# A change to a kernel

A Trainium2 kernel in Tile. Each change is traced through the code before it is run; then its result is given, and at the end why.

## The inputs

The reference program's inputs, by name, type and shape:

~~~text
x: float32 [2, 1024, 256]
ctx_1024: float32 [2, 64, 256]
mask_BxSxS2_bk1: bool [2, 1024, 64]
L0_attn_w_q: float32 [16, 256, 64]
L0_attn_w_k: float32 [16, 256, 64]
L0_attn_w_v: float32 [16, 256, 64]
L0_attn_w_o: float32 [1024, 256]
L0_xattn_W_kv: float32 [256, 512]
L0_xattn_b_kv: float32 [512]
L0_xattn_W_q: float32 [256, 256]
L0_xattn_b_q: float32 [256]
L0_xattn_W1: float32 [256, 1024]
L0_xattn_b1: float32 [1024]
L0_xattn_W2: float32 [1024, 256]
L0_xattn_b2: float32 [256]
L0_ffn_Wr: float32 [256, 8]
L0_ffn_br: float32 [8]
L0_ffn_W1: float32 [8, 256, 1024]
L0_ffn_b1: float32 [8, 1024]
L0_ffn_W2: float32 [8, 1024, 256]
L0_ffn_b2: float32 [8, 256]
L1_attn_W_qkv: float32 [256, 768]
L1_attn_b_qkv: float32 [768]
L1_attn_W_proj: float32 [256, 256]
L1_attn_b_proj: float32 [256]
L1_xattn_wq: float32 [256, 256]
L1_xattn_wk: float32 [256, 256]
L1_xattn_wv: float32 [256, 256]
L1_xattn_wo: float32 [256, 256]
L1_ffn_clip_x: float32 [1]
L1_ffn_clip_down: float32 [1]
L1_ffn_w_gate: float32 [704, 256]
L1_ffn_w_up: float32 [704, 256]
L1_ffn_w_down: float32 [256, 704]
~~~

## The kernel

This version passes the check below. Parts that the changes do not touch are left out, as marked.

~~~python
from contextlib import ExitStack
import concourse.bass as bass
import concourse.tile as tile
from concourse import mybir, bass_isa
from concourse.masks import make_identity
from concourse._compat import with_exitstack
F32 = mybir.dt.float32
BF16 = mybir.dt.bfloat16
U8 = mybir.dt.uint8
AF = mybir.ActivationFunctionType
ALU = mybir.AluOpType
AX = mybir.AxisListType
P = 128
B, S, D = 2, 1024, 256
T = B * S
NG = 4
GT = T // NG
SK = 64
E = 8
EPS = 1e-5
QMAX = 127.0
MAGIC = 12582912.0
R_XK, R_XQ, R_XB1, R_MB1, R_LQ, R_LK = 0, 2, 4, 12, 76, 80
class Decoder:
    def __init__(self, ctx, tc, t):
        self.ctx, self.tc, self.nc, self.t = ctx, tc, tc.nc, t
        self.n_evac = 0
        pool = lambda name, bufs, **kw: ctx.enter_context(tc.tile_pool(name=name, bufs=bufs, **kw))
        self.const = pool("const", 1)
        self.wp = pool("weights", 4)
        self.xp = pool("x", 6)
        self.rp = pool("r", 4)
        self.sm = pool("small", 4)
        self.ps_s = pool("ps_s", 2, space=bass.MemoryType.PSUM)
        self.ps_t = pool("ps_t", 3, space=bass.MemoryType.PSUM)
        self.ps_a = pool("ps_a", 1, space=bass.MemoryType.PSUM)
    def wide(self):
        return self.ps_s.tile([P, 2, 512], F32, tag="s", name="wide")
    def bank(self):
        return self.ps_t.tile([P, 512], F32, tag="t", name="bank")
    def acc(self):
        return self.ps_a.tile([P, 512], F32, tag="a", name="acc")
    def evac(self, out, in_, scale=None):
        nc = self.nc
        self.n_evac += 1
        if self.n_evac % 2:
            if scale is None:
                nc.vector.tensor_copy(out, in_)
            else:
                nc.vector.tensor_scalar(out, in_, scale, None, ALU.mult)
        elif scale is None:
            nc.scalar.copy(out, in_)
        else:
            nc.scalar.activation(out, in_, AF.Copy, scale=scale)
    def weight(self, src, parts, cols):
        w = self.wp.tile([P, 2048], F32, tag="w", name="w")
        v = w[:, : parts * cols].rearrange("p (a c) -> p a c", a=parts)
        if src is not None:
            self.nc.sync.dma_start(v, src)
        return v
    def setup(self):
        nc, t, const = self.nc, self.t, self.const
        self.ident = const.tile([P, P], F32, name="ident")
        make_identity(nc, self.ident)
        self.identb = const.tile([P, P], BF16, name="identb")
        nc.vector.tensor_copy(self.identb, self.ident)
        self.nhalf = const.tile([P, 4], F32, name="nhalf")
        nc.gpsimd.memset(self.nhalf, -0.5)
        self.x = []
        for g in range(NG):
            xg = self.xp.tile([P, 4, D], F32, tag="x", name="xg")
            b, h = divmod(g, 2)
            nc.sync.dma_start(
                xg, t["x"][b, h * GT : (h + 1) * GT, :].rearrange("(i p) d -> p i d", p=P)
            )
            self.x.append(xg)
        rows = const.tile([P, P], F32, name="rows")
        nc.gpsimd.memset(rows, 0.0)
        q = nc.scalar
        q.dma_start(rows[R_XK : R_XK + 2, :], t["L0_xattn_b_kv"][0:D].rearrange("(r c) -> r c", c=P))
        q.dma_start(rows[R_XQ : R_XQ + 2, :], t["L0_xattn_b_q"].rearrange("(r c) -> r c", c=P))
        q.dma_start(rows[R_XB1 : R_XB1 + 8, :], t["L0_xattn_b1"].rearrange("(r c) -> r c", c=P))
        q.dma_start(rows[R_MB1 : R_MB1 + 64, :], t["L0_ffn_b1"].rearrange("e (r c) -> (e r) c", c=P))
        for r, lo in ((R_LQ, 0), (R_LK, D)):
            q.dma_start(
                rows[r : r + 4, :].rearrange("g (j i) -> g j i", i=32)[:, :, 0:16],
                t["L1_attn_b_qkv"][lo : lo + D].rearrange("(g j i) -> g j i", g=4, i=16),
            )
        ps = self.bank()
        nc.tensor.transpose(ps[:, 0:P], rows, self.ident)
        self.cols = const.tile([P, P], F32, name="cols")
        nc.vector.tensor_copy(self.cols, ps[:, 0:P])
        def row(name, src, n):
            r = const.tile([P, n], F32, name=name)
            q.dma_start(r, src.partition_broadcast(P))
            return r
        self.xbv = row("xbv", t["L0_xattn_b_kv"][D : 2 * D], D)
        self.xb2 = row("xb2", t["L0_xattn_b2"], D)
        self.br = row("br", t["L0_ffn_br"], E)
        self.lbv = row("lbv", t["L1_attn_b_qkv"][2 * D : 3 * D], D)
        self.lbp = row("lbp", t["L1_attn_b_proj"], D)
        self.clip = const.tile([P, 2], F32, name="clip")
        q.dma_start(self.clip[:, 0:1], t["L1_ffn_clip_x"].partition_broadcast(P))
        q.dma_start(self.clip[:, 1:2], t["L1_ffn_clip_down"].partition_broadcast(P))
        self.mb2 = const.tile([E, D], F32, name="mb2")
        q.dma_start(self.mb2, t["L0_ffn_b2"])
        ctxn = const.tile([P, D], F32, name="ctxn")
        q.dma_start(ctxn, t["ctx_1024"].rearrange("b s d -> (b s) d"))
        ps = self.bank()
        for c in range(2):
            nc.tensor.transpose(ps[:, c * P : (c + 1) * P], ctxn[:, c * P : (c + 1) * P], self.ident)
        self.ctxT = const.tile([P, 2, P], F32, name="ctxT")
        nc.vector.tensor_copy(self.ctxT.rearrange("p a c -> p (a c)"), ps[:, 0 : 2 * P])
    def transposed(self, xg):
        nc = self.nc
        xT = self.xp.tile([P, 2, GT], F32, tag="xT", name="xT")
        for c in range(2):
            ps = self.bank()
            for i in range(4):
                nc.tensor.transpose(
                    ps[:, i * P : (i + 1) * P], xg[:, i, c * P : (c + 1) * P], self.ident
                )
            self.evac(xT[:, c, :], ps)
        return xT
    def layernorm(self, r):
        nc = self.nc
        mv = self.sm.tile([P, 4, 2], F32, tag="mv", name="mv")
        for i in range(4):
            st = self.sm.tile([P, 6], F32, tag="st", name="st")
            nc.vector.bn_stats(st, r[:, i, :])
            nc.vector.bn_aggr(mv[:, i, :], st)
        ve = self.sm.tile([P, 4], F32, tag="ve", name="ve")
        nc.vector.tensor_scalar(ve, mv[:, :, 1], EPS, None, ALU.add)
        rstd = self.sm.tile([P, 4], F32, tag="rstd", name="rstd")
        nc.gpsimd.tensor_tensor(rstd, ve, self.nhalf, ALU.pow)
        x = self.xp.tile([P, 4, D], F32, tag="x", name="xg")
        for i in range(4):
            nc.vector.tensor_scalar(
                x[:, i, :], r[:, i, :], mv[:, i, 0:1], rstd[:, i : i + 1], ALU.subtract, ALU.mult
            )
        return x
    def attention(self, b, pools, G, hp, wq, wk, wv, xT, scale, bq=None, bk=None, bv=None):
        nc = self.nc
        st = P // hp
        ptp, pp, qkp, vp, aop = pools
        aoT = aop.tile([P, G, S], F32, tag="aoT", name="aoT")
        units = []
        for g in range(G):
            for qb in range(4):
                for j in range(0, hp, 2):
                    units.append((g, qb, j))
        made = {}
        def project(g):
            cols = slice(g * P, (g + 1) * P)
            out = []
            for w, bias, by in ((wq, bq, scale), (wk, bk, None)):
                d = qkp.tile([P, S], F32, tag="qk", name="qk")
                ps = self.wide()
                for blk in range(2):
                    for c in range(2):
                        nc.tensor.matmul(
                            ps[:, blk, :], lhsT=w[:, c, cols], rhs=xT[2 * b + blk][:, c, :],
                            start=c == 0, stop=c == 1,
                        )
                flat = ps.rearrange("p a c -> p (a c)")
                if bias is None:
                    self.evac(d, flat, by)
                else:
                    nc.vector.tensor_scalar(
                        d, flat, self.cols[:, bias + g : bias + g + 1], by or 1.0, ALU.add, ALU.mult
                    )
                out.append(d)
            v = vp.tile([P, 8, P], F32, tag="v", name="v")
            ps = self.wide().rearrange("p a (k c) -> p (a k) c", c=P)
            for kt in range(8):
                for c in range(2):
                    nc.tensor.matmul(
                        ps[:, kt, :],
                        lhsT=xT[2 * b + kt // 4][:, c, (kt % 4) * P : (kt % 4 + 1) * P],
                        rhs=wv[:, c, cols], start=c == 0, stop=c == 1,
                    )
            if bv is None:
                self.evac(v, ps)
            else:
                nc.vector.tensor_tensor(
                    v, ps, bv[:, cols].unsqueeze(1).to_broadcast([P, 8, P]), ALU.add
                )
            return (*out, v)
        def softmax(unit, qt):
            g, qb, j = unit
            qT, kT, _ = made[g]
            q0 = qb * 256 + qt * P
            sc = [self.wide(), self.wide()]
            for kb in range(2):
                for h in range(2):
                    rows = slice((j + h) * st, (j + h + 1) * st)
                    nc.tensor.matmul(
                        sc[h][:, kb, :], lhsT=qT[rows, q0 : q0 + P],
                        rhs=kT[rows, kb * 512 : (kb + 1) * 512], start=True, stop=True,
                    )
            out = []
            for h in range(2):
                nm = self.sm.tile([P, 1], F32, tag="nm", name="nm")
                nc.vector.tensor_reduce(nm, sc[h], AX.XY, ALU.max, negate=True)
                p = pp.tile([P, S], F32, tag="p", name="p")
                sum_ = self.sm.tile([P, 1], F32, tag="sum", name="sum")
                nc.scalar.activation(
                    p, sc[h].rearrange("p a c -> p (a c)"), AF.Exp, bias=nm, accum_out=sum_
                )
                rs = self.sm.tile([P, 1], F32, tag="rs", name="rs")
# ... lines 211 to 213 left out
            return out
        def turn(p, pT, qt):
            for half in range(2):
                ps = self.bank()
                for k in range(4):
                    kt = half * 4 + k
                    nc.tensor.transpose(
                        ps[:, k * P : (k + 1) * P], p[:, kt * P : (kt + 1) * P], self.ident
                    )
                self.evac(
                    pT[:, half * 4 : half * 4 + 4, qt * P : (qt + 1) * P],
                    ps.rearrange("p (k q) -> p k q", q=P),
                )
        state = {}
        def finish(unit, qt, probs):
            g, qb, j = unit
            if qt == 0:
                state["pT"] = [ptp.tile([P, 8, 256], F32, tag="pT", name="pT") for _ in range(2)]
# ... lines 232 to 247 left out
        steps = [(u, qt) for u in units for qt in range(2)]
        made[0] = project(0)
        last = None
        for n, (u, qt) in enumerate(steps):
# ... lines 252 to 258 left out
        return aoT
    def projected(self, aT, wo, nchunk, i0):
        ps = self.acc().rearrange("p (i d) -> p i d", i=2)
        for i in range(2):
            for c in range(nchunk):
                self.nc.tensor.matmul(
                    ps[:, i, :], lhsT=aT[:, c, (i0 + i) * P : (i0 + i + 1) * P], rhs=wo[:, c, :],
                    start=c == 0, stop=c == nchunk - 1,
                )
        return ps
    def after_attention(self, b, aoT, wo, G, residual):
        for h in range(2):
            g = 2 * b + h
            r = self.rp.tile([P, 4, D], F32, tag="r", name="r")
            for i in range(0, 4, 2):
                ps = self.projected(aoT, wo, G, h * 4 + i)
                residual(g, i, r[:, i : i + 2, :], ps)
            self.x[g] = self.layernorm(r)
    def attention_pools(self, s):
        return [
            s.enter_context(self.tc.tile_pool(name=n, bufs=k))
            for n, k in (("pT", 3), ("p", 3), ("qk", 4), ("v", 2), ("aoT", 1))
        ]
    def l0_attn(self):
        nc, t = self.nc, self.t
        xT = [self.transposed(x) for x in self.x]
# ... lines 285 to 293 left out
        wo = self.weight(t["L0_attn_w_o"].rearrange("(g p) d -> p g d", p=P), 8, D)
        def residual(g, i, r, ps):
            nc.vector.scalar_tensor_tensor(
                r.rearrange("p i d -> p (i d)"),
                self.x[g][:, i : i + 2, :].rearrange("p i d -> p (i d)"), 2.0,
                ps.rearrange("p i d -> p (i d)"), ALU.mult, ALU.add,
            )
        nxT = [None] * NG
# ... lines 302 to 308 left out
        self.xT = nxT
    def l0_xattn(self):
# ... lines 311 to 315 left out
        with ExitStack() as s:
            one = s.enter_context(self.tc.tile_pool(name="xa1", bufs=1))
            two = s.enter_context(self.tc.tile_pool(name="xa2", bufs=2))
            kT = one.tile([P, 2, P], F32, name="xkT")
            v = one.tile([SK, B, D], F32, name="xv")
# ... lines 321 to 344 left out
            for g in range(NG):
                b = g // 2
                xT = self.xT[g]
                xb = self.rp.tile([P, 4, D], F32, tag="r", name="r")
# ... lines 349 to 351 left out
                qT = two.tile([P, 2, GT], F32, name="xqT")
# ... lines 353 to 371 left out
                nm = self.sm.tile([P, 4], F32, tag="nm4", name="nm4")
                nc.vector.tensor_reduce(nm, sc, AX.X, ALU.max, negate=True)
                p = two.tile(wide4, F32, name="xp")
                nc.vector.tensor_tensor(p, sc, nm.unsqueeze(2).to_broadcast(wide4), ALU.add)
                nc.scalar.activation(p, p, AF.Exp)
                sum_ = self.sm.tile([P, 4], F32, tag="sum4", name="sum4")
                nc.vector.tensor_reduce(sum_, p, AX.X, ALU.add)
                rs = self.sm.tile([P, 4], F32, tag="rs4", name="rs4")
# ... lines 380 to 384 left out
                pT = two.tile([SK, GT], F32, name="xpT")
# ... lines 386 to 391 left out
                oT = two.tile([P, 2, GT], F32, name="xoT")
                self.evac(oT, ps)
                hT = two.tile([P, 8, GT], F32, name="xhT")
# ... lines 395 to 407 left out
                for i in range(0, 4, 2):
                    ps = self.projected(hT, w2, 8, i)
                    nc.vector.tensor_tensor(xb[:, i : i + 2, :], ps, xb[:, i : i + 2, :], ALU.add)
                self.x[g] = self.layernorm(xb)
                nxT.append(self.transposed(self.x[g]))
            self.xT = nxT
    def entmax(self, pool):
        nc, t = self.nc, self.t
        NT = T // P
        full = [P, NT, E]
        wr = pool.tile([P, 2, E], F32, name="wr")
        nc.sync.dma_start(wr, t["L0_ffn_Wr"].rearrange("(c p) e -> p c e", p=P))
        ps = self.acc()[:, 0 : NT * E].rearrange("p (n e) -> p n e", e=E)
        for n in range(NT):
            for c in range(2):
                nc.tensor.matmul(
                    ps[:, n, :], lhsT=self.xT[n // 4][:, c, (n % 4) * P : (n % 4 + 1) * P],
                    rhs=wr[:, c, :], start=c == 0, stop=c == 1,
                )
        xs = pool.tile(full, F32, name="xs")
        nc.vector.tensor_tensor(xs, ps, self.br.unsqueeze(1).to_broadcast(full), ALU.add)
        nc.vector.tensor_scalar(xs, xs, 0.5, None, ALU.mult)
        small = lambda name: pool.tile([P, NT], F32, name=name)
        mx, lo, dm, tau, f_lo, sum_, pr = map(small, ("mx", "lo", "dm", "tau", "flo", "esum", "pr"))
        u = pool.tile(full, F32, name="u")
        p = pool.tile(full, F32, name="gates")
        def power(at):
            nc.vector.tensor_tensor(u, xs, at.unsqueeze(2).to_broadcast(full), ALU.subtract)
            nc.vector.scalar_tensor_tensor(p, u, 0.0, u, ALU.max, ALU.mult)
            nc.vector.tensor_reduce(sum_, p, AX.X, ALU.add)
        nc.vector.tensor_reduce(mx, xs, AX.X, ALU.max)
        nc.vector.tensor_scalar(lo, mx, -1.0, None, ALU.add)
        nc.vector.tensor_scalar(dm, mx, -((1.0 / E) ** 0.5), None, ALU.add)
        nc.vector.tensor_tensor(dm, dm, lo, ALU.subtract)
        power(lo)
        nc.vector.tensor_scalar(f_lo, sum_, -1.0, None, ALU.add)
        for _ in range(25):
            nc.vector.tensor_scalar(dm, dm, 0.5, None, ALU.mult)
            nc.vector.tensor_tensor(tau, lo, dm, ALU.add)
            power(tau)
            nc.vector.scalar_tensor_tensor(pr, sum_, -1.0, f_lo, ALU.add, ALU.mult)
            nc.vector.scalar_tensor_tensor(pr, pr, 0.0, dm, ALU.is_ge, ALU.mult)
            nc.vector.tensor_tensor(lo, lo, pr, ALU.add)
        nc.vector.reciprocal(sum_, sum_)
        nc.vector.tensor_tensor(u, p, sum_.unsqueeze(2).to_broadcast(full), ALU.mult)
        nc.vector.scalar_tensor_tensor(p, u, 1e-9, u, ALU.is_gt, ALU.mult)
        return p
    def l0_ffn(self):
        nc, t = self.nc, self.t
        with ExitStack() as s:
            one = s.enter_context(self.tc.tile_pool(name="moe1", bufs=1))
            two = s.enter_context(self.tc.tile_pool(name="moe2", bufs=3))
            gates = self.entmax(one)
            accs = []
            def begin():
                gT = one.tile([E, T], F32, name="gT")
                for h in range(4):
                    ps = self.bank()
                    for i in range(4):
                        nc.tensor.transpose(
                            ps[0:E, i * P : (i + 1) * P], gates[:, h * 4 + i, :], self.ident
                        )
                    self.evac(gT[:, h * GT : (h + 1) * GT], ps[0:E, :])
                for g in range(NG):
                    a = self.rp.tile([P, 4, D], F32, tag="r", name="r")
                    for i in range(0, 4, 2):
                        ps = self.acc().rearrange("p (i d) -> p i d", i=2)
                        for k in range(2):
                            n = g * 4 + i + k
                            nc.tensor.matmul(
                                ps[:, k, :], lhsT=gT[:, n * P : (n + 1) * P], rhs=self.mb2,
                                start=True, stop=True,
                            )
                        nc.vector.tensor_tensor(
                            a[:, i : i + 2, :], ps, self.x[g][:, i : i + 2, :], ALU.add
                        )
                    accs.append(a)
            def hidden(e, g, w1):
                hT = two.tile([P, 8, GT], F32, name="mhT")
                for f in range(0, 8, 2):
                    ps = self.wide()
                    for k in range(2):
                        for c in range(2):
                            nc.tensor.matmul(
                                ps[:, k, :], lhsT=w1[:, c, (f + k) * P : (f + k + 1) * P],
                                rhs=self.xT[g][:, c, :], start=c == 0, stop=c == 1,
                            )
                    for k in range(2):
                        col = R_MB1 + e * 8 + f + k
                        bias = self.cols[:, col : col + 1]
                        if f == 0 and k == 0:
                            nc.vector.tensor_scalar(
                                hT[:, f + k, :], ps[:, k, :], bias, 0.0, ALU.add, ALU.max
                            )
                        else:
                            nc.scalar.activation(hT[:, f + k, :], ps[:, k, :], AF.Relu, bias=bias)
                return hT
            def gather(e, g, hT, w2):
                if not accs:
                    begin()
                for i in range(0, 4, 2):
                    ps = self.projected(hT, w2, 8, i)
                    for k in range(2):
                        a = accs[g][:, i + k, :]
                        nc.vector.scalar_tensor_tensor(
                            a, ps[:, k, :], gates[:, g * 4 + i + k, e : e + 1], a, ALU.mult, ALU.add
                        )
            last = None
            for e in range(E):
                w1 = self.weight(t["L0_ffn_W1"][e].rearrange("(c p) f -> p c f", p=P), 2, 4 * D)
                w2 = self.weight(t["L0_ffn_W2"][e].rearrange("(f p) d -> p f d", p=P), 8, D)
                for g in range(NG):
                    hT = hidden(e, g, w1)
                    if last is not None:
                        gather(*last)
                    last = (e, g, hT, w2)
            gather(*last)
            for g in range(NG):
                self.x[g] = self.layernorm(accs[g])
            self.xT = [self.transposed(x) for x in self.x]
    def l1_attn(self):
        nc, t = self.nc, self.t
        wqkv = self.weight(t["L1_attn_W_qkv"].rearrange("(c p) o -> p c o", p=P), 2, 3 * D)
        with ExitStack() as s:
            one = s.enter_context(self.tc.tile_pool(name="la1", bufs=1))
            pools = self.attention_pools(s)
            w = []
            for k in range(3):
                v = self.weight(None, 2, 512)
                nc.gpsimd.memset(v, 0.0)
                nc.gpsimd.tensor_copy(
                    v.rearrange("p c (h i) -> p c h i", i=32)[:, :, :, 0:16],
                    wqkv[:, :, k * D : (k + 1) * D].rearrange("p c (h i) -> p c h i", i=16),
                )
                w.append(v)
            bv = one.tile([P, 512], F32, name="lbvp")
            nc.gpsimd.memset(bv, 0.0)
            nc.gpsimd.tensor_copy(
                bv.rearrange("p (h i) -> p h i", i=32)[:, :, 0:16],
                self.lbv.rearrange("p (h i) -> p h i", i=16),
            )
            wo = one.tile([P, 4, D], F32, name="lwo")
            nc.gpsimd.memset(wo, 0.0)
            for j in range(4):
                nc.sync.dma_start(
                    wo[32 * j : 32 * j + 16, :, :],
                    t["L1_attn_W_proj"].rearrange("(g j i) d -> j i g d", g=4, j=4)[j],
                )
            def residual(g, i, r, ps):
                nc.gpsimd.tensor_tensor(
                    r, self.x[g][:, i : i + 2, :],
                    self.lbp.unsqueeze(1).to_broadcast([P, 2, D]), ALU.add,
                )
                nc.vector.tensor_tensor(r, ps, r, ALU.add)
            nxT = [None] * NG
            for b in range(B):
                aoT = self.attention(b, pools, 4, 4, *w, self.xT, 0.25, R_LQ, R_LK, bv)
                self.after_attention(b, aoT, wo, 4, residual)
                for g in (2 * b, 2 * b + 1):
                    nxT[g] = self.transposed(self.x[g])
            self.xT = nxT
    def l1_xattn(self):
        nc, t = self.nc, self.t
        H = 16
        with ExitStack() as s:
            one = s.enter_context(self.tc.tile_pool(name="lx1", bufs=1))
            two = s.enter_context(self.tc.tile_pool(name="lx2", bufs=2))
            mask = one.tile([P, T // P, SK], U8, name="mask")
            nc.sync.dma_start(
                mask, t["mask_BxSxS2_bk1"].rearrange("b (n p) k -> p (b n) k", p=P)
            )
            keep = one.tile([P, T // P, SK], U8, name="keep")
            nc.vector.tensor_scalar(keep, mask, 0.0, None, ALU.is_equal)
            wT = []
            for name in ("wq", "wk", "wv", "wo"):
                w = two.tile([P, 2, D], F32, name="lxw")
                nc.sync.dma_start(w, t["L1_xattn_" + name].rearrange("(o p) d -> p o d", p=P))
                ps = self.bank()
                for d in range(2):
                    for o in range(2):
                        k = 2 * d + o
                        nc.tensor.transpose(
                            ps[:, k * P : (k + 1) * P], w[:, o, d * P : (d + 1) * P], self.ident
                        )
                v = one.tile([P, 2, D], F32, name=f"lx{name}T")
                self.evac(v.rearrange("p a c -> p (a c)"), ps)
                wT.append(v)
            wqT, wkT, wvT, woT = wT
            ofhead = one.tile([P, 8], F32, name="ofhead")
            nc.vector.tensor_reduce(
                ofhead, self.ident.rearrange("p (h i) -> p h i", i=16), AX.X, ALU.add
            )
            ps = self.bank()
            for m in range(2):
                for c in range(2):
# ... lines 603 to 606 left out
            kT = one.tile([P, 2, P], F32, name="lxkT")
            self.evac(kT.rearrange("p a c -> p (a c)"), ps[:, 0 : 2 * P])
            kblk = one.tile([P, B, 2, 8, SK], F32, name="kblk")
            blk = [P, 8, SK]
            for b in range(B):
                for m in range(2):
                    nc.vector.tensor_tensor(
                        kblk[:, b, m],
                        kT[:, m, b * SK : (b + 1) * SK].unsqueeze(1).to_broadcast(blk),
                        ofhead.unsqueeze(2).to_broadcast(blk), ALU.mult,
                    )
            twice = one.tile([P, 2, B, 2, SK], F32, name="twice")
            for k in range(2):
                nc.vector.tensor_copy(
                    twice[:, :, :, k, :], self.ctxT.rearrange("p c (b k) -> p c b k", b=B)
                )
            ps = self.bank()
            for b in range(B):
                for c in range(2):
# ... lines 626 to 630 left out
            vblk = one.tile([P, B, H, 16], F32, name="vblk")
            nc.gpsimd.memset(vblk, 0.0)
            for k in range(2):
                rows = slice(k * SK, (k + 1) * SK)
                for b in range(B):
                    nc.vector.tensor_copy(
                        vblk[rows, b].rearrange("p (m k) i -> p m k i", k=2)[:, :, k, :],
                        ps[rows, b * D : (b + 1) * D].rearrange("p (m k i) -> p m k i", k=2, i=16)[:, :, k, :],
                    )
            wide = [P, H, SK]
            for g in range(NG):
                b = g // 2
                xT = self.xT[g]
                qT = two.tile([P, 2, GT], F32, name="lxqT")
                ps = self.wide()
                for m in range(2):
                    for c in range(2):
                        nc.tensor.matmul(
                            ps[:, m, :], lhsT=wqT[:, c, m * P : (m + 1) * P], rhs=xT[:, c, :],
                            start=c == 0, stop=c == 1,
                        )
                self.evac(qT, ps, 0.25)
                pT = two.tile([P, 8, GT], F32, name="lxpT")
                for i in range(4):
                    p = two.tile(wide, F32, name="lxp", bufs=3)
                    nc.gpsimd.memset(p, -1e10)
                    ps = self.wide()
                    for m in range(2):
                        nc.tensor.matmul(
                            ps[:, m, :], lhsT=qT[:, m, i * P : (i + 1) * P],
                            rhs=kblk[:, b, m].rearrange("p h k -> p (h k)"), start=True, stop=True,
                        )
                    nc.vector.copy_predicated(
                        p, keep[:, g * 4 + i, :].unsqueeze(1).to_broadcast(wide),
                        ps.rearrange("p m (h k) -> p (m h) k", k=SK),
                    )
                    nm = self.sm.tile([P, H], F32, tag="nmh", name="nmh")
                    nc.vector.tensor_reduce(nm, p, AX.X, ALU.max, negate=True)
                    nc.vector.tensor_tensor(p, p, nm.unsqueeze(2).to_broadcast(wide), ALU.add)
                    nc.scalar.activation(p, p, AF.Exp)
                    sum_ = self.sm.tile([P, H], F32, tag="sumh", name="sumh")
                    nc.vector.tensor_reduce(sum_, p, AX.X, ALU.add)
                    rs = self.sm.tile([P, H], F32, tag="rsh", name="rsh")
                    nc.vector.reciprocal(rs, sum_)
                    nc.gpsimd.tensor_tensor(p, p, rs.unsqueeze(2).to_broadcast(wide), ALU.mult)
                    for half in range(2):
                        tp = self.bank()
                        for k in range(4):
                            m = half * 4 + k
                            nc.tensor.transpose(
                                tp[:, k * P : (k + 1) * P],
                                p[:, 2 * m : 2 * m + 2, :].rearrange("p h k -> p (h k)"), self.ident,
                            )
                        self.evac(
                            pT[:, half * 4 : half * 4 + 4, i * P : (i + 1) * P],
                            tp.rearrange("p (k q) -> p k q", q=P),
                        )
                aoT = two.tile([P, 2, GT], F32, name="lxaoT")
# ... lines 689 to 698 left out
                r = self.rp.tile([P, 4, D], F32, tag="r", name="r")
# ... lines 700 to 705 left out
    def rounded(self, out, v, by, tail):
        nc = self.nc
        nc.vector.tensor_scalar(v, v, by, QMAX, ALU.mult, ALU.min)
        nc.vector.tensor_scalar(v, v, -QMAX - 1.0, MAGIC, ALU.max, ALU.add)
        tail.tensor_scalar(out, v, -MAGIC, 1.0, ALU.add, ALU.mult)
    def l1_ffn(self, out):
        nc, t = self.nc, self.t
        I = 704
        NI = 6
        last = I - 5 * P
        with ExitStack() as s:
            one = s.enter_context(self.tc.tile_pool(name="lf1", bufs=1))
            prep = s.enter_context(ExitStack())
            two = prep.enter_context(self.tc.tile_pool(name="lf2", bufs=2))
            sig = one.tile([P, 2], F32, name="sig")
            nc.scalar.activation(sig, self.clip, AF.Sigmoid)
            def scales(w, n):
                sc = one.tile([P, 2, n], F32, name=f"sc{len(made)}")
                nc.vector.tensor_reduce(sc[:, 0, :], w, AX.X, ALU.max, apply_absolute_value=True)
                nc.vector.tensor_scalar(sc[:, 0, :], sc[:, 0, :], 1.0 / QMAX, None, ALU.mult)
                nc.vector.reciprocal(sc[:, 1, :], sc[:, 0, :])
                return sc[:, 0, :], sc[:, 1, :]
            made = []
            for name in ("w_gate", "w_up"):
                w = two.tile([P, NI, D], F32, name="fw")
# ... lines 731 to 735 left out
                wq = two.tile([P, NI, D], BF16, name="fwq")
                for c in range(NI):
                    self.rounded(wq[:, c, :], w[:, c, :], rc[:, c : c + 1], nc.vector)
                wT = one.tile([P, 2, NI * P], BF16, name=f"{name}T")
                for d in range(2):
                    ps = self.ps_t.tile([P, 1024], BF16, tag="t", name="bankb")
# ... lines 742 to 748 left out
            w = two.tile([P, 2, I], F32, name="fwd")
            nc.sync.dma_start(w, t["L1_ffn_w_down"].rearrange("(c p) i -> p c i", p=P))
            sd, rc = scales(w, 2)
            wq = two.tile([P, 2, I], BF16, name="fwdq")
            for c in range(2):
                self.rounded(wq[:, c, :], w[:, c, :], rc[:, c : c + 1], nc.vector)
            wdT = one.tile([P, NI, D], BF16, name="wdT")
            for c in range(NI):
                n = P if c < NI - 1 else last
                ps = self.ps_t.tile([P, 1024], BF16, tag="t", name="bankb")
# ... lines 759 to 763 left out
            ones = one.tile([P, P], F32, name="ones")
            nc.gpsimd.memset(ones, 1.0)
            ps = self.bank()
            for d in range(2):
                dg = two.tile([P, P], F32, name="dg")
# ... lines 769 to 772 left out
            srow = one.tile([P, D], F32, name="srow")
            self.evac(srow, ps[:, 0:D])
            prep.close()
            def whole_scale(parts, k, name):
                sc = one.tile([P, 4], F32, name=name)
                nc.vector.tensor_reduce(sc[:, 0:1], parts, AX.X, ALU.max)
                nc.gpsimd.partition_all_reduce(sc[:, 1:2], sc[:, 0:1], P, bass_isa.ReduceOp.max)
                nc.vector.tensor_scalar(
                    sc[:, 2:3], sc[:, 1:2], sig[:, k : k + 1], 1.0 / QMAX, ALU.mult, ALU.mult
                )
                nc.vector.reciprocal(sc[:, 3:4], sc[:, 2:3])
                return sc[:, 2:3], sc[:, 3:4]
            xm = one.tile([P, NG], F32, name="xm")
# ... lines 786 to 792 left out
            big = s.enter_context(self.tc.tile_pool(name="lf3", bufs=1))
            two = s.enter_context(self.tc.tile_pool(name="lf4", bufs=2))
            h = big.tile([P, NI, T], F32, name="h")
            hm = one.tile([P, NI * NG], F32, name="hm")
            nc.gpsimd.memset(hm, 0.0)
            for g in range(NG):
                v = two.tile([P, 4, D], F32, name="xv")
                nc.vector.tensor_scalar(v, self.x[g], rx, QMAX, ALU.mult, ALU.min)
                nc.vector.tensor_scalar(v, v, -QMAX - 1.0, MAGIC, ALU.max, ALU.add)
                xq = two.tile([P, 4, D], BF16, name="xq")
                nc.gpsimd.tensor_scalar(xq, v, -MAGIC, 1.0, ALU.add, ALU.mult)
                xqT = two.tile([P, 2, GT], BF16, name="xqT")
                for c in range(2):
                    ps = self.ps_t.tile([P, 1024], BF16, tag="t", name="bankb")
# ... lines 807 to 811 left out
                for c in range(NI):
# ... lines 813 to 820 left out
                    sl = two.tile([P, GT], F32, name="sl")
# ... lines 822 to 834 left out
            for g in range(NG):
                hq = two.tile([P, NI, GT], BF16, name="hq")
# ... lines 837 to 841 left out
                r = self.rp.tile([P, 4, D], F32, tag="r", name="r")
# ... lines 843 to 857 left out
    def store(self, out, g, x):
        b, h = divmod(g, 2)
        self.nc.sync.dma_start(
            out[b, h * GT : (h + 1) * GT, :].rearrange("(i p) d -> p i d", p=P), x
        )
@with_exitstack
def kernel_body(ctx: ExitStack, tc: tile.TileContext, t, out):
    d = Decoder(ctx, tc, t)
    d.setup()
    d.l0_attn()
    d.l0_xattn()
    d.l0_ffn()
    d.l1_attn()
    d.l1_xattn()
    d.l1_ffn(out)
_INS = [
# ... lines 874 to 882 left out
def kernel(**inputs):
# ... lines 884 to 888 left out
    for name in _INS:
        a = np.ascontiguousarray(inputs[name])
        arrays[f"in_{name}"] = a
        t[name] = nc.dram_tensor(
            f"in_{name}", a.shape, mybir.dt.from_np(a.dtype), kind="ExternalInput"
        ).ap()
    out = nc.dram_tensor("out_0", (B, S, D), F32, kind="ExternalOutput").ap()
# ... lines 896 to 900 left out
~~~

## The check

Each version is built for the chip and then run in the instruction-level simulator with its race detector on. The run must end, and the outputs must be finite and agree with the reference within bounds. A version can fail by a data race, a semaphore race, a deadlock, NaN or inf, wrong values, a read of memory that it has not written, or a refusal by the build. The simulator fills memory that was never written with NaN and refuses most reads of bytes that still belong to an earlier tile. Tile gives a tile its slot at its first write; tiles of one tag take their slots in the order in which the code first writes them, while other ready work may be reordered; a deadlock over slots is found when the kernel is built.

## Change 1, to the kernel above

~~~diff
--- before.py
+++ after.py
@@ -7,6 +7,7 @@
 F32 = mybir.dt.float32
 BF16 = mybir.dt.bfloat16
 U8 = mybir.dt.uint8
+F32R = mybir.dt.float32r
 AF = mybir.ActivationFunctionType
 ALU = mybir.AluOpType
 AX = mybir.AxisListType
@@ -20,7 +21,7 @@
 EPS = 1e-5
 QMAX = 127.0
 MAGIC = 12582912.0
-R_XK, R_XQ, R_XB1, R_MB1, R_LQ, R_LK = 0, 2, 4, 12, 76, 80
+R_XK, R_XQ, R_XB1, R_MB1, R_LQ, R_LK = 0, 2, 4, 12, 76, 78
 class Decoder:
     def __init__(self, ctx, tc, t):
         self.ctx, self.tc, self.nc, self.t = ctx, tc, tc.nc, t
@@ -83,8 +84,7 @@
         q.dma_start(rows[R_MB1 : R_MB1 + 64, :], t["L0_ffn_b1"].rearrange("e (r c) -> (e r) c", c=P))
         for r, lo in ((R_LQ, 0), (R_LK, D)):
             q.dma_start(
-                rows[r : r + 4, :].rearrange("g (j i) -> g j i", i=32)[:, :, 0:16],
-                t["L1_attn_b_qkv"][lo : lo + D].rearrange("(g j i) -> g j i", g=4, i=16),
+                rows[r : r + 2, :], t["L1_attn_b_qkv"][lo : lo + D].rearrange("(r c) -> r c", c=P)
             )
         ps = self.bank()
         nc.tensor.transpose(ps[:, 0:P], rows, self.ident)
@@ -527,44 +527,221 @@
             self.xT = [self.transposed(x) for x in self.x]
     def l1_attn(self):
         nc, t = self.nc, self.t
-        wqkv = self.weight(t["L1_attn_W_qkv"].rearrange("(c p) o -> p c o", p=P), 2, 3 * D)
+        w = self.weight(t["L1_attn_W_qkv"].rearrange("(c p) o -> p c o", p=P), 2, 3 * D)
+        wo = self.weight(t["L1_attn_W_proj"].rearrange("(c p) o -> p c o", p=P), 2, D)
         with ExitStack() as s:
-            one = s.enter_context(self.tc.tile_pool(name="la1", bufs=1))
-            pools = self.attention_pools(s)
-            w = []
-            for k in range(3):
-                v = self.weight(None, 2, 512)
-                nc.gpsimd.memset(v, 0.0)
-                nc.gpsimd.tensor_copy(
-                    v.rearrange("p c (h i) -> p c h i", i=32)[:, :, :, 0:16],
-                    wqkv[:, :, k * D : (k + 1) * D].rearrange("p c (h i) -> p c h i", i=16),
-                )
-                w.append(v)
-            bv = one.tile([P, 512], F32, name="lbvp")
-            nc.gpsimd.memset(bv, 0.0)
-            nc.gpsimd.tensor_copy(
-                bv.rearrange("p (h i) -> p h i", i=32)[:, :, 0:16],
-                self.lbv.rearrange("p (h i) -> p h i", i=16),
+            pool = lambda n, k: s.enter_context(self.tc.tile_pool(name=n, bufs=k))
+            one, qkp, stp, ptp, rawp = pool("la1", 1), pool("qk", 1), pool("st", 2), pool("pT", 8), pool("raw", 2)
+            eye = one.tile([P, 32], F32, name="eye32")
+            nc.vector.tensor_reduce(
+                eye, self.ident.rearrange("p (j c) -> p c j", c=32), AX.X, ALU.add
             )
-            wo = one.tile([P, 4, D], F32, name="lwo")
-            nc.gpsimd.memset(wo, 0.0)
-            for j in range(4):
-                nc.sync.dma_start(
-                    wo[32 * j : 32 * j + 16, :, :],
-                    t["L1_attn_W_proj"].rearrange("(g j i) d -> j i g d", g=4, j=4)[j],
-                )
-            def residual(g, i, r, ps):
-                nc.gpsimd.tensor_tensor(
-                    r, self.x[g][:, i : i + 2, :],
-                    self.lbp.unsqueeze(1).to_broadcast([P, 2, D]), ALU.add,
-                )
-                nc.vector.tensor_tensor(r, ps, r, ALU.add)
+            sel = {}
+            for name, at in (("qh", (0, 2)), ("ql", (1, 3)), ("kh", (0, 1)), ("kl", (2, 3))):
+                f = one.tile([P, P], F32, name=f"sel_{name}")
+                nc.gpsimd.memset(f, 0.0)
+                for k in at:
+                    nc.gpsimd.tensor_copy(
+                        f.rearrange("p (a k i) -> p a k i", a=2, k=4)[:, :, k, :],
+                        eye.rearrange("p (a i) -> p a i", a=2),
+                    )
+                sel[name] = one.tile([P, P], F32R, name=f"selr_{name}")
+                nc.vector.tensor_copy(sel[name], f)
+            ones = one.tile([P, P], F32R, name="onesr")
+            f = one.tile([P, P], F32, name="onesf")
+            nc.gpsimd.memset(f, 1.0)
+            nc.vector.tensor_copy(ones, f)
+            cz = []
+            for k in range(2):
+                z = one.tile([P, 4, 2, 64], F32, name=f"cz{k}")
+                nc.gpsimd.memset(z, 0.0)
+                cz.append(z)
+            def project(b, m):
+                parts = {}
+                for name, lo, bias in (("q", 0, R_LQ), ("k", D, R_LK)):
+                    ps = self.wide()
+                    for blk in range(2):
+                        for c in range(2):
+                            nc.tensor.matmul(
+                                ps[:, blk, :], lhsT=w[:, c, lo + m * P : lo + (m + 1) * P],
+                                rhs=self.xT[2 * b + blk][:, c, :], start=c == 0, stop=c == 1,
+                            )
+                    flat = ps.rearrange("p a c -> p (a c)")
+                    col = self.cols[:, bias + m : bias + m + 1]
+                    hi = qkp.tile([P, S], F32R, name=f"{name}h")
+                    nc.scalar.activation(hi, flat, AF.Identity, bias=col)
+                    rest = qkp.tile([P, S], F32R, name=f"{name}l")
+                    nc.vector.scalar_tensor_tensor(
+                        rest, flat, col, hi.bitcast(F32), ALU.add, ALU.subtract
+                    )
+                    parts[name + "h"], parts[name + "l"] = hi, rest
+                return parts
+            def values(b):
+                v = qkp.tile([P, 8, 288], F32, name="v")
+                nc.gpsimd.memset(v, 1.0)
+                heads = v[:, :, 0:272].rearrange("p k (h i) -> p k h i", i=17)
+                for k in range(0, 8, 4):
+                    ps = self.wide()
+                    for kt in range(k, k + 4):
+                        o = ps.rearrange("p a (i c) -> p (a i) c", c=D)[:, kt - k, :]
+                        for c in range(2):
+                            nc.tensor.matmul(
+                                o, lhsT=self.xT[2 * b + kt // 4][:, c, (kt % 4) * P : (kt % 4 + 1) * P],
+                                rhs=w[:, c, 2 * D : 3 * D], start=c == 0, stop=c == 1,
+                            )
+                    for kt in range(k, k + 4):
+                        o = ps.rearrange("p a (i c) -> p (a i) c", c=D)[:, kt - k, :]
+                        nc.vector.tensor_tensor(
+                            heads[:, kt, :, 0:16], o.rearrange("p (h i) -> p h i", i=16),
+                            self.lbv.rearrange("p (h i) -> p h i", i=16), ALU.add,
+                        )
+                return v
+            def stacks(parts, jp):
+                j = jp % 4
+                rows = slice(32 * j, 32 * j + 32)
+                out = []
+                for name in ("q", "k"):
+                    ps = self.wide()
+                    for blk in range(2):
+                        for k, half in enumerate("hl"):
+                            nc.tensor.matmul(
+                                ps[:, blk, :], lhsT=sel[name + half][rows, :],
+                                rhs=parts[name + half][rows, blk * 512 : (blk + 1) * 512],
+                                start=k == 0, stop=k == 1,
+                            )
+                    st = stp.tile([P, S], F32R, tag=name, name=f"{name}st", bufs=3)
+                    self.evac(st, ps.rearrange("p a c -> p (a c)"))
+                    out.append(st)
+                return out
+            state = {}
+            def maxima(qk, qb, qt):
+                qst, kst = qk
+                if qt == 0:
+                    state["nm"] = self.sm.tile([P, 4, 2], F32, tag="nm8", name="nm8")
+                q0 = qb * 512 + qt * P
+                sc = [self.wide(), self.wide()]
+                for kb in range(2):
+                    for a in range(2):
+                        rows = slice(64 * a, 64 * a + 64)
+                        nc.tensor.matmul(
+                            sc[a][:, kb, :], lhsT=qst[rows, q0 : q0 + P],
+                            rhs=kst[rows, kb * 512 : (kb + 1) * 512], start=True, stop=True,
+                        )
+                for a in range(2):
+                    nc.vector.tensor_reduce(
+                        state["nm"][:, qt, a : a + 1], sc[a], AX.XY, ALU.max, negate=True
+                    )
+            def shifts(n):
+                nm, z = state["nm"], cz[n % 2]
+                hi = self.sm.tile([P, 4, 2], F32R, tag="nmh", name="nmh")
+                nc.vector.tensor_copy(hi, nm)
+                nc.vector.tensor_copy(z[:, :, :, 0], hi.bitcast(F32))
+                nc.vector.tensor_tensor(z[:, :, :, 1], nm, hi.bitcast(F32), ALU.subtract)
+                ps = self.bank()
+                for qt in range(4):
+                    nc.tensor.transpose(
+                        ps[:, qt * P : (qt + 1) * P], z[:, qt].rearrange("p a c -> p (a c)"), self.ident
+                    )
+                c = stp.tile([P, 512], F32R, tag="c", name="c")
+                self.evac(c, ps)
+                return c
+            def weights(qk, qb, c, kt, pT):
+                qst, kst = qk
+                ps = [self.bank(), self.bank()]
+                for a in range(2):
+                    rows = slice(64 * a, 64 * a + 64)
+                    nc.tensor.matmul(
+                        ps[a], lhsT=kst[rows, kt * P : (kt + 1) * P],
+                        rhs=qst[rows, qb * 512 : (qb + 1) * 512], start=True, stop=False,
+                    )
+                for a in range(2):
+                    rows = slice(64 * a, 64 * a + 64)
+                    nc.tensor.matmul(ps[a], lhsT=ones[rows, :], rhs=c[rows, :], start=False, stop=True)
+                for a in range(2):
+                    nc.scalar.activation(pT[a], ps[a], AF.Exp, scale=0.25)
+            def mix(v, jp, kt, pT, av):
+                for a in range(2):
+                    h = 2 * jp + a
+                    o = 32 * (h % 4)
+                    nc.tensor.matmul(
+                        av[o : o + 32, :], lhsT=v[:, kt, 17 * h : 17 * h + 32], rhs=pT[a],
+                        start=kt == 0, stop=kt == 7, tile_position=(0, o),
+                    )
+            def quotient(av, a_tok, quad):
+                raw = rawp.tile([P, 512], F32, tag="raw", name="raw")
+                self.evac(raw, av)
+                ps = self.bank().rearrange("p (t h i) -> p t h i", t=4, h=4)
+                for qt in range(4):
+                    nc.tensor.transpose(
+                        ps[:, qt].rearrange("p h i -> p (h i)"), raw[:, qt * P : (qt + 1) * P], self.ident
+                    )
+                rz = self.sm.tile([P, 4, 4], F32, tag="rz", name="rz")
+                nc.vector.reciprocal(rz, ps[:, :, :, 16])
+                nc.vector.tensor_tensor(
+                    a_tok[:, :, quad, :].rearrange("p t (h i) -> p t h i", i=16), ps[:, :, :, 0:16],
+                    rz.unsqueeze(3).to_broadcast([P, 4, 4, 16]), ALU.mult,
+                )
             nxT = [None] * NG
+            def output(b, qb, a_tok):
+                g = 2 * b + qb
+                aT = rawp.tile([P, 2, GT], F32, tag="aT", name="aT")
+                for c in range(2):
+                    ps = self.bank()
+                    for i in range(4):
+                        nc.tensor.transpose(
+                            ps[:, i * P : (i + 1) * P],
+                            a_tok[:, i, 2 * c : 2 * c + 2, :].rearrange("p a i -> p (a i)"), self.ident,
+                        )
+                    self.evac(aT[:, c, :], ps)
+                r = self.rp.tile([P, 4, D], F32, tag="r", name="r")
+                for i in range(0, 4, 2):
+                    ps = self.projected(aT, wo, 2, i)
+                    rv = r[:, i : i + 2, :]
+                    nc.gpsimd.tensor_tensor(
+                        rv, self.x[g][:, i : i + 2, :], self.lbp.unsqueeze(1).to_broadcast([P, 2, D]), ALU.add
+                    )
+                    nc.vector.tensor_tensor(rv, ps, rv, ALU.add)
+                self.x[g] = self.layernorm(r)
+                nxT[g] = self.transposed(self.x[g])
             for b in range(B):
-                aoT = self.attention(b, pools, 4, 4, *w, self.xT, 0.25, R_LQ, R_LK, bv)
-                self.after_attention(b, aoT, wo, 4, residual)
-                for g in (2 * b, 2 * b + 1):
-                    nxT[g] = self.transposed(self.x[g])
+                parts, v = project(b, 0), values(b)
+                a_tok = [rawp.tile([P, 4, 4, 64], F32, tag="a_tok", name="a_tok") for _ in range(2)]
+                steps = [(2 * quad + k, qb) for quad in range(4) for qb in range(2) for k in range(2)]
+                qk = {0: stacks(parts, 0)}
+                chunks = [(jp, qb, qt) for jp, qb in steps for qt in range(4)]
+                at = 0
+                def ahead(upto):
+                    nonlocal at, parts
+                    while at < min(upto, len(chunks)):
+                        jp, qb, qt = chunks[at]
+                        if jp not in qk:
+                            if jp == 4:
+                                parts = project(b, 1)
+                            qk[jp] = stacks(parts, jp)
+                        maxima(qk[jp], qb, qt)
+                        at += 1
+                        if qt == 3:
+                            made[jp, qb] = shifts(at // 4)
+                made = {}
+                ahead(6)
+                late = []
+                for n, (jp, qb) in enumerate(steps):
+                    if jp % 2 == 0:
+                        av = self.acc()
+                    for kt in range(8):
+                        pT = [ptp.tile([P, 512], F32, tag="pT", name="pT") for _ in range(2)]
+                        weights(qk[jp], qb, made[jp, qb], kt, pT)
+                        if kt % 2 == 0:
+                            ahead(4 * n + 7 + kt // 2)
+                        late.append((v, jp, kt, pT, av))
+                        if len(late) > 2:
+                            mix(*late.pop(0))
+                    while late:
+                        mix(*late.pop(0))
+                    if jp % 2 == 1:
+                        quotient(av, a_tok[qb], jp // 2)
+                for qb in range(2):
+                    output(b, qb, a_tok[qb])
             self.xT = nxT
     def l1_xattn(self):
         nc, t = self.nc, self.t
~~~

### Trace

1. Hunks in order.
 - `F32R` is added.
 - `R_LK` moves 80 to 78, and the L1 bias rows load as two plain rows of 128 each for q and k.
 - `l1_attn` is rewritten. New pools are `la1`, `qk` (1), `st` (2, q/k stacks 3), `pT` (8) and `raw` (2). New `small` tags are `nm8` and `rz`, and `nmh` is shared.
 - PSUM tags s, t and a are unchanged at 4 + 3 + 1 banks.

2. Bias rows: are they what `project` reads? LQ fills rows 76, 77 and LK rows 78, 79, above MB1's 12..75. After the transpose, `self.cols[:, bias + m]` with m = 0, 1 reads columns 76..79. `self.attention` with the old layout is no longer called from `l1_attn`, so no reader keeps the 32-stride form.

3. Selectors. `eye[p, c]` is 1 where p % 32 == c. `f` is viewed as (a 2, k 4, i 16), so output row 64a+16k+i selects source row 32j+16a+i.
 - q puts hi at k = 0, 2 and lo at 1, 3; k puts hi at 0, 1 and lo at 2, 3.
 - The 64-row contraction gives qh·kh + ql·kh + qh·kl + ql·kl, the full product.
 - jp = 5 gives j = 1, rows 32..63 of m = 1, which are heads 10 and 11. Correct.

4. Are the operands legal? Both operands of each float32r matmul are `F32R`: sel/parts, qst/kst, ones/c. Each is written as `F32R` by a copy, activation or vector op, while memsets go to F32 tiles. `project`, `values` and `mix` are F32 on both sides. `rest` has one PSUM input, `flat`; `hi.bitcast(F32)` is SBUF. The operand starts used here are legal array positions: 0/32/64/96 for the 32-row slices, 0/64 for the 64-row ones. GpSimd touches only SBUF tiles.

5. Could row tiles collide in one PSUM bank? The Trainium skill's PSUM page forbids different row tiles writing one bank × quadrant together. In `maxima`, a = 0 writes `sc[0]` and a = 1 writes `sc[1]`, separate two-bank tiles. In `weights`, `ps[0]` and `ps[1]` are separate banks, and the shift matmul uses the same 64 rows as its opener. `stacks` uses one 32-row slice per tile. `mix` uses all 128 rows and only column tiles differ. No pair of row tiles shares a live bank.

6. Accumulation bits. `mix` opens with `start=kt == 0` on partitions o..o+31, one quadrant per head. For jp = 0, heads 0, 1 go to 0 and 32; for jp = 1, heads 2, 3 go to 64 and 96. The clear covers only the written quadrant, so interleaved heads keep their sums. In `values`, two 256-column groups share a bank, but each ends before the next starts.

7. Is every element of `v` written? The memset fills 288 columns with 1.0, and `heads` overwrites 16 of each 17. h = 15 reads 255..286, inside 288. Row 16 of each quadrant is the sum of exponentials, and rows 17..31 are finite and unused. `rz` reads index 16 of i = 32. `late` is drained before `quotient`, at odd jp, so all four quadrants are written.

8. Shifts. `z` row parts 0 and 1 of each 64 hold hi and remainder of −max; the other 62 are zero from the memset. Transposed, c rows 64a and 64a+1 sum through `ones` to −max per query. The result is exp(0.25·(s − max)), the old scale. `nm` columns: `qt` 0..3 are all written before `shifts` at qt = 3. hi and remainder are rounded separately, so the error stays small.

9. `ahead` by hand.
 - Before the loop, `ahead(6)` does chunks 0..5 and makes shift 0.
 - Step 0, kt = 0: upto 7, chunk 6. kt = 2: upto 8, chunk 7 and shift 1. kt = 6: upto 10.
 - Step n therefore has c(n) and c(n+1) live. c(n+1) takes the slot of c(n−1), whose reads precede it: two slots suffice.
 - Last: step 14 reaches 4·14+8 = 64, so shift 15 exists before step 15, and `min` stops further chunks.
 - `at` is incremented before `shifts(at // 4)`, giving 1, 2, …, 16. This alternates `cz` harmlessly.

10. Stacks with three slots: could jp = 3 wait for a reader behind it? Its first chunk is 20, reached at step 3, kt = 4 (12+7+2 = 21). jp = 0's last `weights` were in step 2. Live are 1, 2, 3. jp = 4's first chunk is 32, at step 6, kt = 4; live are 2, 3, 4. jp = 5 comes at step 7, after jp = 2's end at step 6. `project(b, 1)` rewrites single-slot parts only after `stacks(parts, 3)` issued. No cycle.

11. Other slots. `pT`: three pairs in `late` at most, 6 of 8. Tag t: two banks for a `weights` pair plus one for `shifts` or a transpose, each freed by an evacuation that needs nothing later. Tag s: `maxima` takes both, after `stacks` evacuated. Tag a: `av` is evacuated in `quotient` before the next `acc`, and `output` uses it only after the last. `a_tok`: two per b, read in `output`. xT: 4 old + 2 new = 6; the seventh needs `self.xT[0]`, last read by b = 0's projections.

12. Output layout. Feature is quad·64 + 16·(h%4) + i, and chunk c takes quads 2c and 2c+1, features 128c onward, matching `wo` as "(c p) o". Query block qb matches g = 2b+qb. `self.xT` changes only after both batches.

13. Space, in bytes per partition, small tiles rounded to 32.
 - const 9056; weights 32768; x and xT 49152; r 16384; small about 2432, printed tags. Together 109792.
 - `la1` 128+4096+1024+4096 = 9344; `qk` 16384+9216 = 25600; `st` 24576+4096 = 28672; `pT` 16384; `raw` 4096+8192+8192 = 20480. Together 100480.
 - The total is 210272 against about 208 KiB, leaving about 2,500. The left-out lines could add small tags to `small`, not visible here; the printed sum fits.

14. `nmh` is shared by an [P,4,2] and a later [P,16] tile; slots take the larger, 64 bytes. Left-out parts of `l1_xattn` and `l1_ffn` are unchanged and read `self.x` and `self.xT`, both supplied in the old shape.

15. Weighing: no fault emerged. The riskiest access is `mix` accumulating four heads in one bank, closed by `av[o : o + 32, :]` with `o = 32 * (h % 4)`, one quadrant each. Remaining doubt lies in the thin space margin and builder rules on float32r. The forecast is a pass.

Verdict before the run: it passes the check (chance of passing: 82 in 100).

### Result

The version passed the check.

## Why change 1 passed

A near version deadlocked:

~~~text
DeadlockException: Deadlock detected!
Tile v_14140 (needed by I-14141, InstMemset from kernel.py::581) is waiting for a slot of tag 'v' (without tag= or offset=, a tile's tag is its name) of pool 'qk' (bufs=1); all of that tag's slots are held by v_11508.
Tile acc_11768 (needed by I-11826, InstMatmult from kernel.py::666) is waiting for a slot of tag 'a' of pool 'ps_a' (bufs=1); all of that tag's slots are held by acc_11613.
[cut]
~~~

From that version to this one:

~~~diff
--- before.py
+++ after.py
@@ -610,5 +610,5 @@
                                 start=k == 0, stop=k == 1,
                             )
-                    st = stp.tile([P, S], F32R, tag=name, name=f"{name}st")
+                    st = stp.tile([P, S], F32R, tag=name, name=f"{name}st", bufs=3)
                     self.evac(st, ps.rearrange("p a c -> p (a c)"))
                     out.append(st)
@@ -707,6 +707,5 @@
                 parts, v = project(b, 0), values(b)
                 a_tok = [rawp.tile([P, 4, 4, 64], F32, tag="a_tok", name="a_tok") for _ in range(2)]
-                av = [None, None]
-                steps = [(jp, qb) for jp in range(8) for qb in range(2)]
+                steps = [(2 * quad + k, qb) for quad in range(4) for qb in range(2) for k in range(2)]
                 qk = {0: stacks(parts, 0)}
                 chunks = [(jp, qb, qt) for jp, qb in steps for qt in range(4)]
@@ -729,5 +728,5 @@
                 for n, (jp, qb) in enumerate(steps):
                     if jp % 2 == 0:
-                        av[qb] = self.acc()
+                        av = self.acc()
                     for kt in range(8):
                         pT = [ptp.tile([P, 512], F32, tag="pT", name="pT") for _ in range(2)]
@@ -735,5 +734,5 @@
                         if kt % 2 == 0:
                             ahead(4 * n + 7 + kt // 2)
-                        late.append((v, jp, kt, pT, av[qb]))
+                        late.append((v, jp, kt, pT, av))
                         if len(late) > 2:
                             mix(*late.pop(0))
@@ -741,5 +740,5 @@
                         mix(*late.pop(0))
                     if jp % 2 == 1:
-                        quotient(av[qb], a_tok[qb], jp // 2)
+                        quotient(av, a_tok[qb], jp // 2)
                 for qb in range(2):
                     output(b, qb, a_tok[qb])
~~~

The likeliest break was over slots. `ps_a` has one slot for tag a, and an attention accumulator holds it from its first write in `mix` until `quotient` evacuates it. The passing order is `(2 * quad + k, qb)`: n = 0 and 1 are (0, 0) and (1, 0). The even jp takes the bank and the next step's odd jp releases it, so one accumulator is live.

The near version ran (0, 0), (0, 1), (1, 0). It took `av[1]` at n = 1, while `av[0]` was released only after n = 2. The message shows this: acc_11768 waits for the only slot, held by acc_11613. The wait of v_14140 for v_11508 is likely a consequence: blocked `mix` calls never finish reading the first `v`.

The new order keeps jp = 0 alive through n = 2, where `ahead` reaches chunk 16 at kt = 4 (8 + 7 + 2 = 17) and builds the stacks of jp = 2. With 0, 1 and 2 live, `bufs=3` gives each its own slot. With two slots, the stacks of jp = 2 would wait for jp = 0's last reads, the `weights` calls of n = 2 at kt = 5 to 7, which stand later in the code. Those calls do not need the new stacks, so this may be only a stall; it was not run.

The slot rule comes from the stated Tile behaviour and the message. Sharing the bank is safe by the skill's PSUM page: each head writes its own quadrant, `av[o : o + 32, :]`.

The trace in hindsight. The forecast was right. Step 11 decided it: `av` is evacuated in `quotient` before the next `acc`. Step 10 adds that the three stacks live at each hand-over fit their three slots. Step 11 stated this in one clause without running the step order; n = 0 to 3 confirm it. It did not count tag v, whose single slot frees after the first batch's last `mix`.

Recounted: chunk 20 falls at n = 3, kt = 4; chunk 32 at n = 6, kt = 4; the printed space is 210272 bytes, leaving about 2,500.

Step 13 rested partly on left-out lines for the `small` tags. The pass settles its space doubt and the builder's acceptance of the float32r operands. It settles nothing about timing or bank collisions on a chip.

To carry over. When a loop nest over accumulators is reordered, list for each step which accumulators and which operand stacks are live, and compare both counts with the `bufs` of their tags, since an order that lowers one count can raise the other.
